# A change to a kernel

A Trainium2 kernel in raw Bass. Each change is traced through the code before it is run; then its result is given, and at the end why.

## The inputs

The reference program's inputs, by name, type and shape:

~~~text
x: float32 [6250, 128]
src: int32 [100000]
dst: int32 [100000]
edge_weight: float32 [100000]
L0_gnn_W_pre: float32 [128, 128]
L0_gnn_b_pre: float32 [128]
L0_gnn_W_conv: float32 [3, 128, 128]
L0_gnn_b_conv: float32 [3, 128]
L0_gnn_W_upd: float32 [3, 256, 128]
L0_gnn_b_upd: float32 [3, 128]
L1_gnn_W1: float32 [128, 128]
L1_gnn_b1: float32 [128]
L1_gnn_WA: float32 [128, 128]
L1_gnn_WB: float32 [4, 128]
L1_gnn_W2: float32 [128, 256]
L1_gnn_b2: float32 [128]
L2_gnn_W1: float32 [257, 128]
L2_gnn_b1: float32 [128]
L2_gnn_W2: float32 [128, 128]
L2_gnn_b2: float32 [128]
L2_gnn_U1: float32 [256, 128]
L2_gnn_c1: float32 [128]
L2_gnn_U2: float32 [128, 128]
L2_gnn_c2: float32 [128]
L3_gnn_W_msg: float32 [128, 128]
L3_gnn_b_msg: float32 [128]
L3_gnn_W_att: float32 [256, 1]
L3_gnn_b_att: float32 [1]
L3_gnn_W_ih: float32 [384, 128]
L3_gnn_b_ih: float32 [384]
L3_gnn_W_hh: float32 [384, 128]
L3_gnn_b_hh: float32 [384]
L3_gnn_gamma: float32 [128]
L3_gnn_beta: float32 [128]
~~~

## The kernel

This version passes the check below. Parts that the changes do not touch are left out, as marked.

~~~python
import concourse.bass as bass
from concourse import mybir
from contextlib import ExitStack
D = 128
N = 6250
E = 100000
P = 128
BLOCKS = -(-N // P)
NP_ = BLOCKS * P
TILES = -(-E // P)
GROUP = 4
RING = 16
SLOTS = -(-(TILES + BLOCKS - 1) // RING) * RING
SJ = -(-(SLOTS + GROUP) // P)
SPAD = SJ * P
TPAD = SJ * P
QUADS = SLOTS // GROUP
QPL = RING // GROUP
CREDIT = RING + GROUP
LOOPS = SLOTS // RING
CB = 7
CH = CB * P
CHUNKS = BLOCKS // CB
MIX = 4
BY_V = (0, 2)
LAG_O = 3
PARTS = 3
BANK_BLOCKS = 14
LAYERS = 3
ONES = 160
W_L1 = ONES + MIX
W_L3 = D + 4
EPS = 1e-5
FAR = -10000.0
LOW = -3.0e38
MATS_A0 = ["pre", "c0", "c1", "c2", "n0", "n1", "n2", "s0", "s1", "s2"]
MATS_A3 = ["msg", "ir", "iz", "in", "hr", "hz", "hn", "att_d"]
MATS_B = ["W1", "WA", "o_agg", "o_H", "W1s", "W1d", "W2", "U1h", "U1a", "U2"]
COLS = ["pre", "c0", "c1", "c2", "u0", "u1", "u2", "g_b1", "b2", "c1_", "att", "r", "z", "in", "hn", "r2", "z2", "gamma", "beta", "b1_"]
ROWS = ["pre", "o1", "o2", "msg"]
PRE = (("ln0", 0), ("pre_rows", 1))
# ... lines 42 to 46 left out
GRU = (("r", 0), ("z", 0), ("in", 0))
def in_steps(stages):
    return [(name, step - lag) for step in range(CHUNKS + max(lag for _, lag in stages)) for name, lag in stages if 0 <= step - lag < CHUNKS]
def one_by_one(*stages):
    return [(name, c) for name in stages for c in range(CHUNKS)]
BY_A = {"t_dl0", "t_dlL", "ln0", "pre_T", "xn0", "xn1", "xn2", "h0", "h1", "h2", "ln1", "H", "G", "meanT", "ln2", "u", "ln3", "ad", "hn", "r", "z"}
UNITS = [(name, 0) for name in ("off", "slot", "t_idx", "t_dl0", "t_dl", "t_dlL")] + in_steps(PRE) + one_by_one("pre_T")
for _l in range(LAYERS):
    UNITS += in_steps(L0_OUT[_l])
UNITS += in_steps(L1_IN) + [("sumT", 0), ("sumT", 1)] + one_by_one("meanT")
# ... lines 57 to 59 left out
EVAC = ["A" if name in BY_A else "V" for name, _ in UNITS]
UNIT = {unit_: u for u, unit_ in enumerate(UNITS)}
def evacs(u):
    return EVAC[:u + 1].count(EVAC[u])
PASSES = ["L0a", "L0b", "L0c", "L1", "L2", "L3"]
def gnn(nc, io, out, debug=None):
    fp32, i32, bf16 = mybir.dt.float32, mybir.dt.int32, mybir.dt.bfloat16
    DVE = mybir.EngineType.DVE
    ALU, ACT = mybir.AluOpType, mybir.ActivationFunctionType
    ctx = ExitStack()
    with ctx:
        def sb(name, shape, dt=fp32):
            return ctx.enter_context(nc.sbuf_tensor(name, shape, dt))
        def sem(name):
            return ctx.enter_context(nc.semaphore(name))
        def dram(name, shape, dt=fp32):
            return nc.dram_tensor(name, shape, dt)
        tab0 = [dram(f"tab_L0_{l}", [NP_, D]) for l in range(LAYERS)]
# ... lines 78 to 85 left out
        pl = sb("planes", [P, 6, NP_])
# ... lines 87 to 90 left out
        scaled = sb("scaled", [P, 4, MIX * P])
        idxT = sb("idxT", [P, SPAD], i32)
        idx_now = sb("idx_now", [P, 2, RING], i32)
        dlT = sb("dlT", [P, SPAD])
        dl0T = sb("dl0T", [P, SPAD])
        dlLT = sb("dlLT", [P, SPAD])
        blk = sb("blk", [1, SPAD], i32)
        cst = sb("cst", [P, 2 * P])
        slot_id = sb("slot_id", [P, SJ])
# ... lines 100 to 110 left out
        small = sb("small", [P, 10, SJ])
        fl = sb("fl", [P, SJ, 2], i32)
        fli = sb("fli", [P, SJ, 2], i32)
        flf = sb("flf", [P, SJ, 2])
        nt = sb("nt", [P, SJ, 2])
        tsi = sb("tsi", [P, SJ], i32)
        bsi = sb("bsi", [P, SJ], i32)
        ident, iota = cst[:, 0:P], cst[:, P:2 * P]
        A = lambda name: matA[:, MATS_A0.index(name), :]
        A3 = lambda name: matA[:, MATS_A3.index(name), :]
        B = lambda name: matB[:, MATS_B.index(name), :]
        col = lambda name: cols[:, COLS.index(name):COLS.index(name) + 1]
        over_blocks = lambda name, k: brow[:, ROWS.index(name), :].rearrange("p (o d) -> p o d", o=1).broadcast_to([P, k, D])
        ps = ctx.enter_context(nc.psum_tensor("ps", [P, 8, 512], fp32))
        flat = ps[:, :, :].rearrange("p b n -> p (b n)")
        unit = lambda u, n=CH: flat[:, (u % 4) * 1024:(u % 4) * 1024 + n]
        ld_first, ld_cst, ld_x, ld_wA, ld_wB, ld_misc = (sem(f"ld_{n}") for n in ("first", "cst", "x", "wA", "wB", "misc"))
        ld_slots = sem("ld_slots")
        st_slots = sem("st_slots")
        ld_blk = sem("ld_blk")
        tab_written = sem("tab_written")
        x_moved = sem("x_moved")
        maxed = sem("maxed")
# ... lines 134 to 137 left out
        dve_setup = sem("dve_setup")
        node_done = sem("node_done")
        out_A, out_V = sem("out_A"), sem("out_V")
        normed = sem("normed")
# ... lines 142 to 144 left out
        sel_ready = sem("sel_ready")
        mm_done = sem("mm_done")
        acc_done = sem("acc_done")
# ... lines 148 to 153 left out
        hid_out = sem("hid_out")
        hb_top, hb_mid, hb_low = sem("hb_top"), sem("hb_mid"), sem("hb_low")
        msg_done = sem("msg_done")
        msg_out = sem("msg_out")
        run_ready = sem("run_ready")
        runT_done = sem("runT_done")
        runT_out = sem("runT_out")
# ... lines 161 to 171 left out
        def free_banks(pe, u):
            if u >= 4:
                pe.wait_ge(out_sem[EVAC[u - 4]], evacs(u - 4))
        def await_out(eng, name, c):
            u = UNIT[name, c]
            eng.wait_ge(out_sem[EVAC[u]], evacs(u))
        def await_unit(eng, name, c):
            eng.wait_ge(node_done, UNIT[name, c] + 1)
        XP = {"L0": 5, "L1": 5, "L2": 1, "L3": 1}
        rows_view = lambda p, w=D: pl[:, p, :].rearrange("p (b d) -> p b d", d=w)
        wide = lambda p, w: pl[:, p:p + 2, :].rearrange("p a n -> p (a n)")[:, 0:BLOCKS * w].rearrange("p (b d) -> p b d", d=w)
        dram_rows = lambda t: t[:, :].rearrange("(b p) d -> p b d", p=P)
        iota_s = pl[:, 4, 0:SPAD]
        cmp = pl[:, 0, :].rearrange("p (k s) -> p k s", s=SPAD)
        got = pl[:, 1, 0:SJ * 4 * P].bitcast(i32).rearrange("p (j c e) -> p j c e", j=SJ, c=4)
        got_w = pl[:, 2, 0:SJ * P].rearrange("p (j e) -> p j e", j=SJ)
        gotf = pl[:, 3, 0:SJ * 4 * P].rearrange("p (j c e) -> p j c e", j=SJ, c=4)
        base = 4 * SJ * P
        tmpw = lambda n, k=1: pl[:, n, base:base + k * SJ * P]
        eq = tmpw(1).rearrange("p (j e) -> p j e", j=SJ)
        rr = pl[:, 2, SJ * P:2 * SJ * P].bitcast(bf16).rearrange("p (j c e) -> p j c e", j=SJ, c=2)
        dl0r = pl[:, 2, 3 * SJ * P:4 * SJ * P].rearrange("p (j e) -> p j e", j=SJ)
        dlLr = pl[:, 2, 4 * SJ * P:5 * SJ * P].rearrange("p (j e) -> p j e", j=SJ)
        dlr = pl[:, 2, 5 * SJ * P:6 * SJ * P].rearrange("p (j e) -> p j e", j=SJ)
        wpart = pl[:, 4, SPAD:SPAD + 2 * SJ * P].bitcast(bf16).rearrange("p (k j e) -> p k j e", k=4, j=SJ)
        rest = pl[:, 4, 3 * SPAD:4 * SPAD].rearrange("p (j e) -> p j e", j=SJ)
        upper, ones = (pl[:, 4, 4 * SPAD + k * P:4 * SPAD + (k + 1) * P] for k in range(2))
        cw = pl[0:1, 4, 5 * SPAD:5 * SPAD + 2 * D].rearrange("p (c d) -> p c d", c=2)
        cpart = pl[0:1, 4, 5 * SPAD + 2 * D:5 * SPAD + 4 * D].bitcast(bf16).rearrange("p (c d) -> p c d", c=4)[:, 0:3, :]
        mean = scaled[:, 0, 0:BLOCKS * MIX].rearrange("p (b m) -> p b m", m=MIX)
        mrest = scaled[:, 1, 0:BLOCKS * MIX].rearrange("p (b m) -> p b m", m=MIX)
        mpart = scaled[:, 2, 0:BLOCKS * PARTS * MIX // 2].bitcast(bf16).rearrange("p (b k m) -> p b k m", k=PARTS, m=MIX)
# ... lines 204 to 206 left out
        W_S = W_L1 - D
        SM = lambda i: small[:, i, :]
        srcf, dstf, dprevf, dnextf = (gotf[:, :, c, :] for c in range(4))
# ... lines 210 to 221 left out
        def used(p, s):
            return s + (CREDIT + p * SLOTS + 1)
        def added(p, s):
            return s + (CREDIT + p * (SLOTS + 1) + 2)
        def selected(p, q):
            return q + (p * (QUADS + 1) - (1 if p > 4 else 0) + 1)
        def blocks_at(engine, slot):
            return nc.values_load_multi_w_load_instructions(
                blk[0:1, bass.ds(slot, GROUP)], engines=[engine], min_val=0, max_val=NP_ - P,
                skip_runtime_bounds_check_because="the set-up clamps them")[1]
        def stages_of(it, q, lag):
            if isinstance(it, str):
                return q < lag
            return q >= lag if isinstance(it, int) else True
        @block.sync
        def _(sp):
# ... lines 238 to 243 left out
            sp.dma_start(matA[:, :, :], io["matsA0"]).then_inc(ld_wA, 16)
            sp.dma_start(cols[:, :], io["cols"]).then_inc(ld_misc, 16)
            sp.dma_start(side[:, :, :], io["side"]).then_inc(ld_misc, 16)
            sp.dma_start(brow[:, :, :], io["brow"].rearrange("(o r) d -> o r d", o=1).broadcast_to([P, len(ROWS), D])).then_inc(ld_misc, 16)
            sp.dma_start(pick[:, :, :], io["pick"]).then_inc(ld_misc, 16)
            sp.dma_start(cw[:, 0, :], io["w1c"]).then_inc(ld_misc, 16)
            sp.dma_start(matB[:, :, :], io["matsB"]).then_inc(ld_wB, 16)
            sp.wait_ge(dve_setup, 14)
            sp.dma_start(blk_d[:].rearrange("(j q) -> q j", q=P), bsi[:, :], allow_slow_non_contiguous=True).then_inc(st_slots, 16)
            sp.wait_ge(st_slots, 16)
            sp.dma_start(blk[0:1, :], blk_d[:].rearrange("(o s) -> o s", o=1)).then_inc(ld_blk, 16)
            sp.wait_ge(dve_setup, 23)
            for c in range(2):
                sp.dma_start(rows_d[c].rearrange("(j q) e -> q j e", q=P), rr[:, :, c, :]).then_inc(st_slots, 16)
            sp.wait_ge(dve_setup, 28)
            for k in range(9):
                sp.dma_start(w_d[k].rearrange("(j q) e -> q j e", q=P), wpart[:, k // 3]).then_inc(st_slots, 16)
            sp.wait_ge(dve_setup, 33)
            sp.dma_start(c_d[:, :].rearrange("(o c) d -> o c d", o=1), cpart[:, :, :]).then_inc(st_slots, 16)
            sp.wait_ge(st_slots, 16 * 13)
            for k in range(3):
                sp.dma_start(c9[3 * k:3 * k + 3, :], c_d[:, :]).then_inc(c_moved, 16)
            def table(stage, t, plane, w=D):
                both = pl[:, plane:plane + 2, :].rearrange("p a n -> p (a n)")
                for c in range(CHUNKS):
                    await_out(sp, stage, c)
                    sp.dma_start(dram_rows(t)[:, c * CB:(c + 1) * CB, :],
                                 both[:, c * CB * w:(c + 1) * CB * w].rearrange("p (b d) -> p b d", d=w)).then_inc(tab_written, 16)
            def stage_idx(p, it, h):
                sp.wait_ge(mm_done, used(p, it * RING - RING - 1))
                sp.dma_start(idx_now[:, h, :], idxT[:, bass.ds(it * RING, RING)]).then_inc(idx_ready[h], 16)
            def stage_all(p):
                with sp.Fori(0, LOOPS // 2) as i:
                    for h in range(2):
                        stage_idx(p, i * 2 + h, h)
            def load_rows(it, q):
                sp.wait_ge(run_ready, it * QPL + q + 1)
                s0 = it * RING + q * GROUP
                sp.dma_start(rowbc[:, q], rows_d[:, bass.ds(s0, GROUP), :].rearrange("(o c) g e -> o c (g e)", o=1).broadcast_to([P, 2, GROUP * P])
                             ).then_inc(rows_in[q], 16)
                sp.dma_start(w9[0:9, q, :], w_d[:, bass.ds(s0, GROUP), :].rearrange("k g e -> k (g e)")).then_inc(rows_in[q], 16)
            await_out(sp, "t_idx", 0)
            table("pre_rows", tab0[0], 3)
            stage_all(0)
            table("rows0", tab0[1], 3)
            stage_all(1)
# ... lines 290 to 359 left out
        def _(dve):
            chain = [0]
            def link(ins):
                chain[0] += 1
                ins.then_inc(dve_setup, 1)
                dve.wait_ge(dve_setup, chain[0])
            dve.wait_ge(ld_first, 16)
            link(dve.tensor_scalar(fli[:, :, :], fl[:, :, :], 7, None, ALU.arith_shift_right))
            link(dve.tensor_copy(flf[:, :, :], fli[:, :, :]))
            link(dve.memset(nt[:, :, :], 1.0))
            link(dve.scalar_tensor_tensor(nt[:, :, 1], flf[:, :, 1], 1.0, flf[:, :, 0], ALU.add, ALU.subtract))
            link(dve.tensor_tensor_scan(SM(0), nt[:, :, 0], nt[:, :, 1], 0.0, ALU.mult, ALU.add))
            link(dve.tensor_tensor(SM(1), SM(0), nt[:, :, 1], ALU.subtract))
            await_unit(dve, "off", 0)
            dve.tensor_copy(SM(2), unit(UNIT["off", 0], SJ)).then_inc(out_V, 1)
            dve.wait_ge(out_V, 1)
            dve.wait_ge(ld_cst, 64)
            for k in range(SJ):
                last = dve.tensor_scalar(cmp[:, k, :], iota_s, small[:, 2, k:k + 1], None, ALU.is_ge)
            link(last)
            await_unit(dve, "slot", 0)
            dve.tensor_copy(small[:, 3:5, :].rearrange("p c j -> p j c"), unit(UNIT["slot", 0], 2 * SJ).rearrange("p (j c) -> p j c", c=2)).then_inc(out_V, 1)
            dve.wait_ge(out_V, 2)
            link(dve.tensor_scalar(SM(5), SM(3), 1.0, None, ALU.subtract))
            link(dve.tensor_copy(tsi[:, :], SM(5)))
            dve.wait_ge(ld_slots, 32 * SJ)
            link(dve.tensor_copy(gotf, got))
            link(dve.tensor_scalar(bsi[:, :], got[:, :, 1, P - 1], 7, None, ALU.arith_shift_right))
            link(dve.tensor_tensor(SM(6), SM(4), bsi[:, :], ALU.subtract))
            link(dve.scalar_tensor_tensor(SM(7), slot_id[:, :], 1.0, SM(6), ALU.add, ALU.subtract))
            link(dve.tensor_scalar(bsi[:, :], SM(7), float(BLOCKS - 1), float(P), ALU.min, ALU.mult))
            link(dve.tensor_scalar(SM(8), SM(7), float(P), None, ALU.mult))
            first = small[:, 8:9, :].rearrange("p o j -> p j o").broadcast_to([P, SJ, P])
            link(dve.tensor_tensor(dlr, dstf, first, ALU.subtract))
            link(dve.tensor_tensor(eq, srcf, dstf, ALU.is_equal))
            link(dve.scalar_tensor_tensor(dl0r, eq, FAR, dlr, ALU.mult, ALU.add))
            link(dve.tensor_tensor(eq, dstf, dnextf, ALU.is_equal))
            link(dve.scalar_tensor_tensor(dlLr, eq, FAR, dlr, ALU.mult, ALU.add))
            link(dve.tensor_tensor(eq, dstf, dprevf, ALU.not_equal))
            link(dve.tensor_scalar(rr[:, :, 1, :], eq, LOW, None, ALU.mult))
            link(dve.tensor_copy(rr[:, :, 0, :], dlr))
            link(dve.tensor_copy(wpart[:, 0], got_w))
            link(dve.tensor_tensor(rest, got_w, wpart[:, 0], ALU.subtract))
            link(dve.tensor_copy(wpart[:, 1], rest))
            link(dve.tensor_tensor(rest, rest, wpart[:, 1], ALU.subtract))
            link(dve.tensor_copy(wpart[:, 2], rest))
            dve.wait_ge(ld_misc, 80)
            link(dve.tensor_copy(cpart[:, 0, :], cw[:, 0, :]))
            link(dve.tensor_tensor(cw[:, 1, :], cw[:, 0, :], cpart[:, 0, :], ALU.subtract))
            link(dve.tensor_copy(cpart[:, 1, :], cw[:, 1, :]))
            link(dve.tensor_tensor(cw[:, 1, :], cw[:, 1, :], cpart[:, 1, :], ALU.subtract))
            link(dve.tensor_copy(cpart[:, 2, :], cw[:, 1, :]))
            await_unit(dve, "t_idx", 0)
            dve.tensor_copy(idxT[:, :], unit(UNIT["t_idx", 0], SPAD)).then_inc(out_V, 1)
            await_unit(dve, "t_dl", 0)
            dve.tensor_copy(dlT[:, :], unit(UNIT["t_dl", 0], SPAD)).then_inc(out_V, 1)
            for s_, n_ in ((mm_done, CREDIT), (acc_done, CREDIT), (run_ready, QPL), (hid_out, QPL),
                           (msg_done, QPL), (msg_out, QPL), (runT_done, QPL), (runT_out, QPL), (maxed, QPL)):
                dve.sem_inc(s_, n_)
            def statistics(n, xp, c):
                for b in range(c * CB, (c + 1) * CB):
                    last = dve.bn_stats(st[:, b, :], rows_view(xp)[:, b, :])
                link(last)
                k = slice(c * CB, (c + 1) * CB)
                dve.tensor_tensor(stat[:, 0, k], st[:, k, 1], st[:, k, 4], ALU.add)
                dve.tensor_tensor(stat[:, 1, k], st[:, k, 1], st[:, k, 4], ALU.subtract)
                link(dve.tensor_tensor(stat[:, 2, k], st[:, k, 2], st[:, k, 5], ALU.add))
                dve.tensor_tensor(stat[:, 1, k], stat[:, 1, k], stat[:, 1, k], ALU.mult)
                dve.tensor_scalar(stat[:, 2, k], stat[:, 2, k], 1.0 / D, EPS, ALU.mult, ALU.add)
                link(dve.tensor_scalar(stat[:, 0, k], stat[:, 0, k], -0.5, None, ALU.mult))
                dve.scalar_tensor_tensor(stat[:, 2, k], stat[:, 1, k], 0.25, stat[:, 2, k], ALU.mult, ALU.add).then_inc(sqrt_in, 1)
            def scales(n, c):
                k = slice(c * CB, (c + 1) * CB)
                dve.wait_ge(sqrt_out, CHUNKS * n + c + 1)
                link(dve.reciprocal(stat[:, 4, k], stat[:, 3, k]))
                dve.tensor_tensor(stat[:, 1, k], stat[:, 0, k], stat[:, 4, k], ALU.mult).then_inc(scales_ready, 1)
            def rows_out(stage, c, plane, bias=None):
                await_unit(dve, stage, c)
                src = unit(UNIT[stage, c]).rearrange("p (b d) -> p b d", d=D)
                dst = rows_view(plane)[:, c * CB:(c + 1) * CB, :]
                if bias is None:
                    dve.tensor_copy(dst, src).then_inc(out_V, 1)
                else:
                    dve.tensor_tensor(dst, src, over_blocks(bias, CB), ALU.add).then_inc(out_V, 1)
            def wide_out(stage, c, plane, w, bias):
                both = wide(plane, w)
                await_unit(dve, stage, c)
                src = unit(UNIT[stage, c], CH).rearrange("p (b d) -> p b d", d=D)
                dst = both[:, c * CB:(c + 1) * CB, 0:D]
                if bias is None:
                    dve.tensor_copy(dst, src)
                else:
                    dve.tensor_tensor(dst, src, over_blocks(bias, CB), ALU.add)
                dve.tensor_copy(both[:, c * CB:(c + 1) * CB, D:D + 4],
                                unit(UNIT[stage, c], CH + 4 * CB)[:, CH:].rearrange("p (b d) -> p b d", d=4)).then_inc(out_V, 1)
            def add_chunk(stage, plane, c):
                await_unit(dve, stage, c)
                x = rows_view(plane)[:, c * CB:(c + 1) * CB, :]
                dve.tensor_tensor(x, x, unit(UNIT[stage, c]).rearrange("p (b d) -> p b d", d=D), ALU.add).then_inc(out_V, 1)
            def add_and_count(n, stage, plane, c):
                add_chunk(stage, plane, c)
                dve.wait_ge(out_V, evacs(UNIT[stage, c]))
                statistics(n, plane, c)
            def bias_x(src, dst, bias, c):
                return dve.tensor_tensor(rows_view(dst)[:, c * CB:(c + 1) * CB, :], rows_view(src)[:, c * CB:(c + 1) * CB, :],
                                         over_blocks(bias, CB), ALU.add)
            def one_hots(dl, t, first_slot):
                a = iota.rearrange("p (o n) -> p o n", o=1).broadcast_to([P, GROUP, P])
                b = dl[:, bass.ds(first_slot, GROUP)].rearrange("p (g o) -> p g o", o=1).broadcast_to([P, GROUP, P])
                return dve.tensor_tensor(onehot[:, t % 2], a, b, ALU.is_equal)
            def add_group(p, it, s, bank, ready):
                first = blocks_at(DVE, it * RING + s)
                ready()
                for g in range(GROUP):
                    dve.wait_ge(acc_done, added(p, it * RING + (s + g - 1)))
                    at = pl[:, 0, bass.ds(first[g], P)]
                    dve.tensor_tensor(at, at, ps[:, bank, g * P:(g + 1) * P], ALU.add).then_inc(acc_done, 1)
            def sum_pass(p, dl):
                if p:
                    dve.wait_ge(sel_ready, selected(p, -1))
                one_hots(dl, 0, 0).then_inc(sel_ready, 1)
                dve.memset(pl[:, 0, :], 0.0).then_inc(acc_done, 1)
                with dve.Fori(0, LOOPS) as i:
                    for q in range(QPL):
                        one_hots(dl, q + 1, i * RING + (q + 1) * GROUP).then_inc(sel_ready, 1)
                        add_group(p, i, q * GROUP, q % 2, lambda: dve.wait_ge(mm_done, used(p, i * RING + (q * GROUP + GROUP - 1))))
            dve.wait_ge(ld_x, 16)
            for c in range(CHUNKS):
                statistics(0, 5, c)
            for c in range(CHUNKS):
                scales(0, c)
            for c in range(CHUNKS):
                rows_out("pre_rows", c, 3, "pre")
            dve.wait_ge(ld_blk, 16)
            for l in range(LAYERS):
                sum_pass(l, dl0T)
                if l < LAYERS - 1:
                    for c in range(CHUNKS):
# ... lines 498 to 521 left out
            def scale_last(it, q, g):
                if g == 0:
                    dve.wait_ge(gathered[q % QPL], (it + q // QPL) * (16 * GROUP) + 16 * GROUP * (3 * LOOPS + 1))
                    dve.wait_ge(sel_ready, selected(3, it * QPL + q))
                s = (q % QPL) * GROUP + g
                dve.tensor_scalar(scaled[:, g, (MIX - 1) * P:MIX * P], onehot[:, q % 2, g, :], ring[:, s, D + MIX - 1:D + MIX], None,
                                  ALU.mult).then_inc(scaled_by_v, 1)
            def mix_step(it, q, more=True):
                one_hots(dlT, q + 1, it * RING + (q + 1) * GROUP).then_inc(sel_ready, 1)
                first = blocks_at(DVE, it * RING + q * GROUP)
                for g in range(GROUP):
                    s = q * GROUP + g
                    dve.wait_ge(mm_done, used(3, it * RING + s))
                    dve.wait_ge(acc_done, added(3, it * RING + s - 1))
                    at = pl[:, 0:MIX + 1, bass.ds(first[g], P)]
                    dve.tensor_tensor(at, at, flat[:, (s % 4) * 1024:(s % 4) * 1024 + (MIX + 1) * P].rearrange("p (m n) -> p m n", n=P),
                                      ALU.add).then_inc(acc_done, 1)
                    if more and g in BY_V:
                        scale_last(it, q + 1, g)
# ... lines 541 to 596 left out
            def transposed_one_hots(it, q):
                dve.wait_ge(mm_done, used(4, it * RING + q * GROUP - 2 * GROUP + GROUP - 1))
                dve.wait_ge(rows_in[q % QPL], (it + (q // QPL)) * 32 + 32)
                dve.tensor_scalar(selT[:, q % 2, :], rowbc[:, q % QPL, 0, :], slot_id[:, 0:1], None, ALU.is_equal).then_inc(st_ready, 1)
# ... lines 601 to 605 left out
            def max_step(it, q):
                at = LOOPS if isinstance(it, str) else it
                T = at * QPL + q
# ... lines 609 to 638 left out
            def weighted(it, q):
                dve.wait_ge(sig_ready, it * QPL + q + 1)
                for g in range(GROUP):
                    last = dve.scalar_tensor_tensor(onehot[:, q % 2, g, :], iota, dlT[:, bass.ds(it * RING + q * GROUP + g, 1)],
                                                    sig[:, q % 4, g * P:(g + 1) * P], ALU.is_equal, ALU.mult)
                last.then_inc(sel_ready, 1)
# ... lines 645 to 675 left out
        def _(act):
            act.wait_ge(ld_misc, 80)
            def out_chunk(stage, c, dst, func, bias=None, rows=P):
                await_unit(act, stage, c)
                if bias is None:
                    act.activation(dst, unit(UNIT[stage, c])[0:rows], func).then_inc(out_A, 1)
                else:
                    act.activation(dst, unit(UNIT[stage, c]), func, bias=col(bias)).then_inc(out_A, 1)
            await_unit(act, "t_dl0", 0)
            act.activation(dl0T[:, :], unit(UNIT["t_dl0", 0], SPAD), ACT.Copy).then_inc(out_A, 1)
            await_unit(act, "t_dlL", 0)
            act.activation(dlLT[:, :], unit(UNIT["t_dlL", 0], SPAD), ACT.Copy).then_inc(out_A, 1)
            def root(n, c):
                act.wait_ge(sqrt_in, CHUNKS * n + c + 1)
                act.activation(stat[:, 3, c * CB:(c + 1) * CB], stat[:, 2, c * CB:(c + 1) * CB], ACT.Sqrt).then_inc(sqrt_out, 1)
            def normalise(n, c, xp, yp):
                act.wait_ge(scales_ready, CHUNKS * n + c + 1)
                for b in range(c * CB, (c + 1) * CB):
                    last = act.activation(rows_view(yp)[:, b, :], rows_view(xp)[:, b, :], ACT.Relu,
                                          scale=stat[:, 4, b:b + 1], bias=stat[:, 1, b:b + 1])
                last.then_inc(normed, 1)
            for c in range(CHUNKS):
                root(0, c)
            for c in range(CHUNKS + 1):
                if c < CHUNKS:
                    normalise(0, c, 5, 3)
                if c == 0:
                    act.wait_ge(st_slots, 16 * 13)
                if c >= 1:
                    out_chunk("ln0", c - 1, chunk(4, c - 1), ACT.Copy)
            for c in range(CHUNKS):
                out_chunk("pre_T", c, chunk(2, c), ACT.Identity, "pre")
            for l in range(LAYERS):
                last_layer = l == LAYERS - 1
# ... lines 710 to 770 left out
            def max_step(it, q):
                at = LOOPS if isinstance(it, str) else it
                T = at * QPL + q
# ... lines 774 to 807 left out
            def attention(it, q):
                act.wait_ge(gathered[q % QPL], (it + q // QPL) * (16 * GROUP) + 16 * GROUP * (5 * LOOPS + 1))
                act.wait_ge(sel_ready, selected(5, it * QPL + q - 4))
                first = blocks_at(mybir.EngineType.Activation, it * RING + q * GROUP)
                for g in range(GROUP):
                    s = q * GROUP + g
                    last = act.activation(sig[:, q % 4, g * P:(g + 1) * P], pl[:, 5, bass.ds(first[g], P)], ACT.Sigmoid,
                                          bias=ring[:, s % RING, D:D + 1])
                last.then_inc(sig_ready, 1)
# ... lines 817 to 833 left out
        def _(pe):
# ... lines 835 to 837 left out
            pe.matmul(unit(u, SJ), upper, nt[:, :, 1], start=True, stop=False)
            pe.matmul(unit(u, SJ), ones, SM(1), start=False, stop=True).then_inc(node_done, 1)
            pe.wait_ge(dve_setup, 7)
            u = UNIT["slot", 0]
            for j in range(SJ):
                for k in range(SJ):
                    last = pe.matmul(unit(u, 2 * SJ)[:, 2 * j:2 * j + 2], cmp[:, k, j * P:(j + 1) * P], nt[:, k, :],
                                     start=(k == 0), stop=(k == SJ - 1))
            last.then_inc(node_done, 1)
            for name, src, after in (("t_idx", srcf, 10), ("t_dl0", dl0r, 18), ("t_dl", dlr, 20), ("t_dlL", dlLr, 20)):
                pe.wait_ge(dve_setup, after)
                u = UNIT[name, 0]
                free_banks(pe, u)
                for j in range(SJ):
                    last = pe.transpose(unit(u, SPAD)[:, j * P:(j + 1) * P], src[:, j, :], ident)
                last.then_inc(node_done, 1)
            def transposes(stage, c, plane, ready):
                u = UNIT[stage, c]
                free_banks(pe, u)
                ready()
                for b in range(CB):
                    last = pe.transpose(unit(u)[:, b * P:(b + 1) * P], block_of(plane, c * CB + b), ident)
                return last
            def transposed(stage, c, plane, ready):
                transposes(stage, c, plane, ready).then_inc(node_done, 1)
            def rows_of(stage, c, terms, ready, extra=None):
                u = UNIT[stage, c]
                free_banks(pe, u)
                ready()
                for b in range(CB):
                    for n, (plane, mat) in enumerate(terms):
                        last = pe.matmul(unit(u)[:, b * P:(b + 1) * P], block_of(plane, c * CB + b), mat,
                                         start=(n == 0), stop=(n == len(terms) - 1))
                if extra:
                    last = four_more(u, c, *extra)
                last.then_inc(node_done, 1)
            def four_more(u, c, plane, mat):
                for b in range(CB):
                    last = pe.matmul(unit(u, 1024)[:, CH + 4 * b:CH + 4 * b + 4], block_of(plane, c * CB + b), mat, start=True, stop=True)
                return last
            def product(stage, c, terms, ready):
                u = UNIT[stage, c]
                free_banks(pe, u)
                ready()
                for a, z in ((0, 512), (512, CH)):
                    for n, (mat, plane) in enumerate(terms):
                        last = pe.matmul(unit(u)[:, a:z], mat, chunk(plane, c)[:, a:z], start=(n == 0), stop=(n == len(terms) - 1))
                last.then_inc(node_done, 1)
            def settled(*stages):
                for stage in stages:
                    await_out(pe, stage, CHUNKS - 1)
            def sum_edges(p):
                with pe.Fori(0, LOOPS) as i:
                    for q in range(QPL):
                        pe.wait_ge(gathered[q], i * (16 * GROUP) + 16 * GROUP * (p * LOOPS + 1))
                        pe.wait_ge(sel_ready, selected(p, i * QPL + q))
                        pe.wait_ge(acc_done, added(p, i * RING + (q - 2) * GROUP + GROUP - 1))
                        for g in range(GROUP):
                            last = pe.matmul(ps[:, q % 2, g * P:(g + 1) * P], ring[:, q * GROUP + g, 0:D], onehot[:, q % 2, g, :], start=True, stop=True)
                        last.then_inc(mm_done, GROUP)
            pe.wait_ge(ld_wA, 16)
            for name, c in in_steps(PRE):
                if name == "ln0":
                    transposed(name, c, 3, lambda: pe.wait_ge(normed, c + 1))
                else:
                    rows_of(name, c, [(4, A("pre"))], lambda: await_out(pe, "ln0", c))
            for c in range(CHUNKS):
                product("pre_T", c, [(A("pre"), 4)], lambda: None)
            settled("pre_rows", "pre_T")
            for l in range(LAYERS):
                sum_edges(l)
                for name, c in in_steps(L0_OUT[l]):
                    if name[:2] == "xn":
                        product(name, c, [(A(f"c{l}"), 0)], lambda: pe.wait_ge(acc_done, added(l, SLOTS - 1)))
                    elif name[:1] == "h":
                        product(name, c, [(A(f"n{l}"), 1), (A(f"s{l}"), 2)], lambda: await_out(pe, f"xn{l}", c))
# ... lines 914 to 982 left out
            def max_step(it, q):
                at = LOOPS if isinstance(it, str) else it
                T = at * QPL + q
# ... lines 986 to 1044 left out
def lay_out(inputs):
# ... lines 1046 to 1052 left out
    src = np.concatenate([g["src"], np.zeros(pad, i32)])
# ... lines 1054 to 1060 left out
    io["cst"] = np.concatenate([
        np.eye(P), np.tile(a, (P, 1)), (a[:, None] < a[None, :]), np.ones((P, P)),
        a[:, None] + P * np.arange(SJ)[None, :], np.tile(np.arange(SPAD), (P, 1))], axis=1).astype(f)
# ... lines 1064 to 1078 left out
    io["pick"] = np.tile((np.arange(PARTS * MIX)[:, None, None] % MIX == np.arange(MIX)[None, :, None]).astype(f), (1, 1, P))
    io["w1c"] = np.ascontiguousarray(w1[2 * D:])
    return {k: np.ascontiguousarray(v) for k, v in io.items()}
def kernel(**inputs):
# ... lines 1083 to 1088 left out
    for name, a in lay_out(inputs).items():
        arrays[f"in_{name}"] = a
        io[name] = nc.dram_tensor(f"in_{name}", a.shape, _mybir.dt.from_np(a.dtype), kind="ExternalInput").ap()
    out = nc.dram_tensor("out_0", (NP_, D), _mybir.dt.from_np(_np.dtype("float32")), kind="ExternalOutput").ap()
# ... lines 1093 to 1096 left out
~~~

## The check

Each version is built for the chip and then run in the instruction-level simulator with its race detector on. The run must end, and the outputs must be finite and agree with the reference within bounds. A version can fail by a data race, a semaphore race, a deadlock, NaN or inf, wrong values, a read of memory that it has not written, or a refusal by the build. The simulator fills memory that was never written with NaN and refuses most reads of bytes that still belong to an earlier tile.

## Change 1, to the kernel above

~~~diff
--- before.py
+++ after.py
@@ -27,6 +27,7 @@
 PARTS = 3
 BANK_BLOCKS = 14
 LAYERS = 3
+LN_STEPS = 4 * CHUNKS
 ONES = 160
 W_L1 = ONES + MIX
 W_L3 = D + 4
@@ -50,7 +51,7 @@
 def one_by_one(*stages):
     return [(name, c) for name in stages for c in range(CHUNKS)]
 BY_A = {"t_dl0", "t_dlL", "ln0", "pre_T", "xn0", "xn1", "xn2", "h0", "h1", "h2", "ln1", "H", "G", "meanT", "ln2", "u", "ln3", "ad", "hn", "r", "z"}
-UNITS = [(name, 0) for name in ("off", "slot", "t_idx", "t_dl0", "t_dl", "t_dlL")] + in_steps(PRE) + one_by_one("pre_T")
+UNITS = [("off", 0), ("slot", 0)] + in_steps(PRE) + [(name, 0) for name in ("t_idx", "t_dl0", "t_dl", "t_dlL")] + one_by_one("pre_T")
 for _l in range(LAYERS):
     UNITS += in_steps(L0_OUT[_l])
 UNITS += in_steps(L1_IN) + [("sumT", 0), ("sumT", 1)] + one_by_one("meanT")
@@ -182,22 +183,21 @@
         wide = lambda p, w: pl[:, p:p + 2, :].rearrange("p a n -> p (a n)")[:, 0:BLOCKS * w].rearrange("p (b d) -> p b d", d=w)
         dram_rows = lambda t: t[:, :].rearrange("(b p) d -> p b d", p=P)
         iota_s = pl[:, 4, 0:SPAD]
-        cmp = pl[:, 0, :].rearrange("p (k s) -> p k s", s=SPAD)
+        cmp = pl[:, 0, 0:SJ * SPAD // 2].bitcast(bf16).rearrange("p (k s) -> p k s", s=SPAD)
+        nt_b = scaled[:, 2, 0:SJ].bitcast(bf16).rearrange("p (j c) -> p j c", c=2)
         got = pl[:, 1, 0:SJ * 4 * P].bitcast(i32).rearrange("p (j c e) -> p j c e", j=SJ, c=4)
         got_w = pl[:, 2, 0:SJ * P].rearrange("p (j e) -> p j e", j=SJ)
         gotf = pl[:, 3, 0:SJ * 4 * P].rearrange("p (j c e) -> p j c e", j=SJ, c=4)
-        base = 4 * SJ * P
-        tmpw = lambda n, k=1: pl[:, n, base:base + k * SJ * P]
-        eq = tmpw(1).rearrange("p (j e) -> p j e", j=SJ)
+        eq = pl[:, 1, 4 * SJ * P:5 * SJ * P].rearrange("p (j e) -> p j e", j=SJ)
         rr = pl[:, 2, SJ * P:2 * SJ * P].bitcast(bf16).rearrange("p (j c e) -> p j c e", j=SJ, c=2)
         dl0r = pl[:, 2, 3 * SJ * P:4 * SJ * P].rearrange("p (j e) -> p j e", j=SJ)
         dlLr = pl[:, 2, 4 * SJ * P:5 * SJ * P].rearrange("p (j e) -> p j e", j=SJ)
         dlr = pl[:, 2, 5 * SJ * P:6 * SJ * P].rearrange("p (j e) -> p j e", j=SJ)
-        wpart = pl[:, 4, SPAD:SPAD + 2 * SJ * P].bitcast(bf16).rearrange("p (k j e) -> p k j e", k=4, j=SJ)
-        rest = pl[:, 4, 3 * SPAD:4 * SPAD].rearrange("p (j e) -> p j e", j=SJ)
+        wpart = pl[:, 3, 4 * SJ * P:6 * SJ * P].bitcast(bf16).rearrange("p (k j e) -> p k j e", k=4, j=SJ)
+        rest = pl[:, 3, 6 * SJ * P:7 * SJ * P].rearrange("p (j e) -> p j e", j=SJ)
         upper, ones = (pl[:, 4, 4 * SPAD + k * P:4 * SPAD + (k + 1) * P] for k in range(2))
-        cw = pl[0:1, 4, 5 * SPAD:5 * SPAD + 2 * D].rearrange("p (c d) -> p c d", c=2)
-        cpart = pl[0:1, 4, 5 * SPAD + 2 * D:5 * SPAD + 4 * D].bitcast(bf16).rearrange("p (c d) -> p c d", c=4)[:, 0:3, :]
+        cw = scaled[0:1, 0, 0:2 * D].rearrange("p (c d) -> p c d", c=2)
+        cpart = scaled[0:1, 1, 0:2 * D].bitcast(bf16).rearrange("p (c d) -> p c d", c=4)[:, 0:3, :]
         mean = scaled[:, 0, 0:BLOCKS * MIX].rearrange("p (b m) -> p b m", m=MIX)
         mrest = scaled[:, 1, 0:BLOCKS * MIX].rearrange("p (b m) -> p b m", m=MIX)
         mpart = scaled[:, 2, 0:BLOCKS * PARTS * MIX // 2].bitcast(bf16).rearrange("p (b k m) -> p b k m", k=PARTS, m=MIX)
@@ -248,17 +248,17 @@
             sp.dma_start(pick[:, :, :], io["pick"]).then_inc(ld_misc, 16)
             sp.dma_start(cw[:, 0, :], io["w1c"]).then_inc(ld_misc, 16)
             sp.dma_start(matB[:, :, :], io["matsB"]).then_inc(ld_wB, 16)
-            sp.wait_ge(dve_setup, 14)
+            sp.wait_ge(dve_setup, LN_STEPS + 14)
             sp.dma_start(blk_d[:].rearrange("(j q) -> q j", q=P), bsi[:, :], allow_slow_non_contiguous=True).then_inc(st_slots, 16)
             sp.wait_ge(st_slots, 16)
             sp.dma_start(blk[0:1, :], blk_d[:].rearrange("(o s) -> o s", o=1)).then_inc(ld_blk, 16)
-            sp.wait_ge(dve_setup, 23)
+            sp.wait_ge(dve_setup, LN_STEPS + 23)
             for c in range(2):
                 sp.dma_start(rows_d[c].rearrange("(j q) e -> q j e", q=P), rr[:, :, c, :]).then_inc(st_slots, 16)
-            sp.wait_ge(dve_setup, 28)
+            sp.wait_ge(dve_setup, LN_STEPS + 28)
             for k in range(9):
                 sp.dma_start(w_d[k].rearrange("(j q) e -> q j e", q=P), wpart[:, k // 3]).then_inc(st_slots, 16)
-            sp.wait_ge(dve_setup, 33)
+            sp.wait_ge(dve_setup, LN_STEPS + 33)
             sp.dma_start(c_d[:, :].rearrange("(o c) d -> o c d", o=1), cpart[:, :, :]).then_inc(st_slots, 16)
             sp.wait_ge(st_slots, 16 * 13)
             for k in range(3):
@@ -282,8 +282,8 @@
                 sp.dma_start(rowbc[:, q], rows_d[:, bass.ds(s0, GROUP), :].rearrange("(o c) g e -> o c (g e)", o=1).broadcast_to([P, 2, GROUP * P])
                              ).then_inc(rows_in[q], 16)
                 sp.dma_start(w9[0:9, q, :], w_d[:, bass.ds(s0, GROUP), :].rearrange("k g e -> k (g e)")).then_inc(rows_in[q], 16)
+            table("pre_rows", tab0[0], 0)
             await_out(sp, "t_idx", 0)
-            table("pre_rows", tab0[0], 3)
             stage_all(0)
             table("rows0", tab0[1], 3)
             stage_all(1)
@@ -363,59 +363,6 @@
                 chain[0] += 1
                 ins.then_inc(dve_setup, 1)
                 dve.wait_ge(dve_setup, chain[0])
-            dve.wait_ge(ld_first, 16)
-            link(dve.tensor_scalar(fli[:, :, :], fl[:, :, :], 7, None, ALU.arith_shift_right))
-            link(dve.tensor_copy(flf[:, :, :], fli[:, :, :]))
-            link(dve.memset(nt[:, :, :], 1.0))
-            link(dve.scalar_tensor_tensor(nt[:, :, 1], flf[:, :, 1], 1.0, flf[:, :, 0], ALU.add, ALU.subtract))
-            link(dve.tensor_tensor_scan(SM(0), nt[:, :, 0], nt[:, :, 1], 0.0, ALU.mult, ALU.add))
-            link(dve.tensor_tensor(SM(1), SM(0), nt[:, :, 1], ALU.subtract))
-            await_unit(dve, "off", 0)
-            dve.tensor_copy(SM(2), unit(UNIT["off", 0], SJ)).then_inc(out_V, 1)
-            dve.wait_ge(out_V, 1)
-            dve.wait_ge(ld_cst, 64)
-            for k in range(SJ):
-                last = dve.tensor_scalar(cmp[:, k, :], iota_s, small[:, 2, k:k + 1], None, ALU.is_ge)
-            link(last)
-            await_unit(dve, "slot", 0)
-            dve.tensor_copy(small[:, 3:5, :].rearrange("p c j -> p j c"), unit(UNIT["slot", 0], 2 * SJ).rearrange("p (j c) -> p j c", c=2)).then_inc(out_V, 1)
-            dve.wait_ge(out_V, 2)
-            link(dve.tensor_scalar(SM(5), SM(3), 1.0, None, ALU.subtract))
-            link(dve.tensor_copy(tsi[:, :], SM(5)))
-            dve.wait_ge(ld_slots, 32 * SJ)
-            link(dve.tensor_copy(gotf, got))
-            link(dve.tensor_scalar(bsi[:, :], got[:, :, 1, P - 1], 7, None, ALU.arith_shift_right))
-            link(dve.tensor_tensor(SM(6), SM(4), bsi[:, :], ALU.subtract))
-            link(dve.scalar_tensor_tensor(SM(7), slot_id[:, :], 1.0, SM(6), ALU.add, ALU.subtract))
-            link(dve.tensor_scalar(bsi[:, :], SM(7), float(BLOCKS - 1), float(P), ALU.min, ALU.mult))
-            link(dve.tensor_scalar(SM(8), SM(7), float(P), None, ALU.mult))
-            first = small[:, 8:9, :].rearrange("p o j -> p j o").broadcast_to([P, SJ, P])
-            link(dve.tensor_tensor(dlr, dstf, first, ALU.subtract))
-            link(dve.tensor_tensor(eq, srcf, dstf, ALU.is_equal))
-            link(dve.scalar_tensor_tensor(dl0r, eq, FAR, dlr, ALU.mult, ALU.add))
-            link(dve.tensor_tensor(eq, dstf, dnextf, ALU.is_equal))
-            link(dve.scalar_tensor_tensor(dlLr, eq, FAR, dlr, ALU.mult, ALU.add))
-            link(dve.tensor_tensor(eq, dstf, dprevf, ALU.not_equal))
-            link(dve.tensor_scalar(rr[:, :, 1, :], eq, LOW, None, ALU.mult))
-            link(dve.tensor_copy(rr[:, :, 0, :], dlr))
-            link(dve.tensor_copy(wpart[:, 0], got_w))
-            link(dve.tensor_tensor(rest, got_w, wpart[:, 0], ALU.subtract))
-            link(dve.tensor_copy(wpart[:, 1], rest))
-            link(dve.tensor_tensor(rest, rest, wpart[:, 1], ALU.subtract))
-            link(dve.tensor_copy(wpart[:, 2], rest))
-            dve.wait_ge(ld_misc, 80)
-            link(dve.tensor_copy(cpart[:, 0, :], cw[:, 0, :]))
-            link(dve.tensor_tensor(cw[:, 1, :], cw[:, 0, :], cpart[:, 0, :], ALU.subtract))
-            link(dve.tensor_copy(cpart[:, 1, :], cw[:, 1, :]))
-            link(dve.tensor_tensor(cw[:, 1, :], cw[:, 1, :], cpart[:, 1, :], ALU.subtract))
-            link(dve.tensor_copy(cpart[:, 2, :], cw[:, 1, :]))
-            await_unit(dve, "t_idx", 0)
-            dve.tensor_copy(idxT[:, :], unit(UNIT["t_idx", 0], SPAD)).then_inc(out_V, 1)
-            await_unit(dve, "t_dl", 0)
-            dve.tensor_copy(dlT[:, :], unit(UNIT["t_dl", 0], SPAD)).then_inc(out_V, 1)
-            for s_, n_ in ((mm_done, CREDIT), (acc_done, CREDIT), (run_ready, QPL), (hid_out, QPL),
-                           (msg_done, QPL), (msg_out, QPL), (runT_done, QPL), (runT_out, QPL), (maxed, QPL)):
-                dve.sem_inc(s_, n_)
             def statistics(n, xp, c):
                 for b in range(c * CB, (c + 1) * CB):
                     last = dve.bn_stats(st[:, b, :], rows_view(xp)[:, b, :])
@@ -463,6 +410,67 @@
             def bias_x(src, dst, bias, c):
                 return dve.tensor_tensor(rows_view(dst)[:, c * CB:(c + 1) * CB, :], rows_view(src)[:, c * CB:(c + 1) * CB, :],
                                          over_blocks(bias, CB), ALU.add)
+            dve.wait_ge(ld_first, 16)
+            link(dve.tensor_scalar(fli[:, :, :], fl[:, :, :], 7, None, ALU.arith_shift_right))
+            link(dve.tensor_copy(flf[:, :, :], fli[:, :, :]))
+            link(dve.memset(nt[:, :, :], 1.0))
+            link(dve.scalar_tensor_tensor(nt[:, :, 1], flf[:, :, 1], 1.0, flf[:, :, 0], ALU.add, ALU.subtract))
+            link(dve.tensor_tensor_scan(SM(0), nt[:, :, 0], nt[:, :, 1], 0.0, ALU.mult, ALU.add))
+            link(dve.tensor_tensor(SM(1), SM(0), nt[:, :, 1], ALU.subtract))
+            await_unit(dve, "off", 0)
+            dve.tensor_copy(SM(2), unit(UNIT["off", 0], SJ)).then_inc(out_V, 1)
+            dve.wait_ge(out_V, 1)
+            dve.wait_ge(ld_cst, 64)
+            dve.tensor_copy(nt_b, nt[:, :, :])
+            for k in range(SJ):
+                last = dve.tensor_scalar(cmp[:, k, :], iota_s, small[:, 2, k:k + 1], None, ALU.is_ge)
+            link(last)
+            await_unit(dve, "slot", 0)
+            dve.tensor_copy(small[:, 3:5, :].rearrange("p c j -> p j c"), unit(UNIT["slot", 0], 2 * SJ).rearrange("p (j c) -> p j c", c=2)).then_inc(out_V, 1)
+            dve.wait_ge(out_V, 2)
+            link(dve.tensor_scalar(SM(5), SM(3), 1.0, None, ALU.subtract))
+            link(dve.tensor_copy(tsi[:, :], SM(5)))
+            dve.wait_ge(ld_x, 16)
+            for c in range(CHUNKS):
+                statistics(0, 5, c)
+            for c in range(CHUNKS):
+                scales(0, c)
+            dve.wait_ge(ld_slots, 32 * SJ)
+            link(dve.tensor_copy(gotf, got))
+            link(dve.tensor_scalar(bsi[:, :], got[:, :, 1, P - 1], 7, None, ALU.arith_shift_right))
+            link(dve.tensor_tensor(SM(6), SM(4), bsi[:, :], ALU.subtract))
+            link(dve.scalar_tensor_tensor(SM(7), slot_id[:, :], 1.0, SM(6), ALU.add, ALU.subtract))
+            link(dve.tensor_scalar(bsi[:, :], SM(7), float(BLOCKS - 1), float(P), ALU.min, ALU.mult))
+            link(dve.tensor_scalar(SM(8), SM(7), float(P), None, ALU.mult))
+            first = small[:, 8:9, :].rearrange("p o j -> p j o").broadcast_to([P, SJ, P])
+            link(dve.tensor_tensor(dlr, dstf, first, ALU.subtract))
+            link(dve.tensor_tensor(eq, srcf, dstf, ALU.is_equal))
+            link(dve.scalar_tensor_tensor(dl0r, eq, FAR, dlr, ALU.mult, ALU.add))
+            link(dve.tensor_tensor(eq, dstf, dnextf, ALU.is_equal))
+            link(dve.scalar_tensor_tensor(dlLr, eq, FAR, dlr, ALU.mult, ALU.add))
+            for c in range(CHUNKS):
+                rows_out("pre_rows", c, 0, "pre")
+            await_unit(dve, "t_idx", 0)
+            dve.tensor_copy(idxT[:, :], unit(UNIT["t_idx", 0], SPAD)).then_inc(out_V, 1)
+            await_unit(dve, "t_dl", 0)
+            dve.tensor_copy(dlT[:, :], unit(UNIT["t_dl", 0], SPAD)).then_inc(out_V, 1)
+            link(dve.tensor_tensor(eq, dstf, dprevf, ALU.not_equal))
+            link(dve.tensor_scalar(rr[:, :, 1, :], eq, LOW, None, ALU.mult))
+            link(dve.tensor_copy(rr[:, :, 0, :], dlr))
+            link(dve.tensor_copy(wpart[:, 0], got_w))
+            link(dve.tensor_tensor(rest, got_w, wpart[:, 0], ALU.subtract))
+            link(dve.tensor_copy(wpart[:, 1], rest))
+            link(dve.tensor_tensor(rest, rest, wpart[:, 1], ALU.subtract))
+            link(dve.tensor_copy(wpart[:, 2], rest))
+            dve.wait_ge(ld_misc, 80)
+            link(dve.tensor_copy(cpart[:, 0, :], cw[:, 0, :]))
+            link(dve.tensor_tensor(cw[:, 1, :], cw[:, 0, :], cpart[:, 0, :], ALU.subtract))
+            link(dve.tensor_copy(cpart[:, 1, :], cw[:, 1, :]))
+            link(dve.tensor_tensor(cw[:, 1, :], cw[:, 1, :], cpart[:, 1, :], ALU.subtract))
+            link(dve.tensor_copy(cpart[:, 2, :], cw[:, 1, :]))
+            for s_, n_ in ((mm_done, CREDIT), (acc_done, CREDIT), (run_ready, QPL), (hid_out, QPL),
+                           (msg_done, QPL), (msg_out, QPL), (runT_done, QPL), (runT_out, QPL), (maxed, QPL)):
+                dve.sem_inc(s_, n_)
             def one_hots(dl, t, first_slot):
                 a = iota.rearrange("p (o n) -> p o n", o=1).broadcast_to([P, GROUP, P])
                 b = dl[:, bass.ds(first_slot, GROUP)].rearrange("p (g o) -> p g o", o=1).broadcast_to([P, GROUP, P])
@@ -478,19 +486,15 @@
                 if p:
                     dve.wait_ge(sel_ready, selected(p, -1))
                 one_hots(dl, 0, 0).then_inc(sel_ready, 1)
+                if p == 0:
+                    dve.wait_ge(tab_written, 16 * CHUNKS)
                 dve.memset(pl[:, 0, :], 0.0).then_inc(acc_done, 1)
                 with dve.Fori(0, LOOPS) as i:
                     for q in range(QPL):
                         one_hots(dl, q + 1, i * RING + (q + 1) * GROUP).then_inc(sel_ready, 1)
                         add_group(p, i, q * GROUP, q % 2, lambda: dve.wait_ge(mm_done, used(p, i * RING + (q * GROUP + GROUP - 1))))
-            dve.wait_ge(ld_x, 16)
-            for c in range(CHUNKS):
-                statistics(0, 5, c)
-            for c in range(CHUNKS):
-                scales(0, c)
-            for c in range(CHUNKS):
-                rows_out("pre_rows", c, 3, "pre")
             dve.wait_ge(ld_blk, 16)
+            await_out(dve, "t_dlL", 0)
             for l in range(LAYERS):
                 sum_pass(l, dl0T)
                 if l < LAYERS - 1:
@@ -681,10 +685,6 @@
                     act.activation(dst, unit(UNIT[stage, c])[0:rows], func).then_inc(out_A, 1)
                 else:
                     act.activation(dst, unit(UNIT[stage, c]), func, bias=col(bias)).then_inc(out_A, 1)
-            await_unit(act, "t_dl0", 0)
-            act.activation(dl0T[:, :], unit(UNIT["t_dl0", 0], SPAD), ACT.Copy).then_inc(out_A, 1)
-            await_unit(act, "t_dlL", 0)
-            act.activation(dlLT[:, :], unit(UNIT["t_dlL", 0], SPAD), ACT.Copy).then_inc(out_A, 1)
             def root(n, c):
                 act.wait_ge(sqrt_in, CHUNKS * n + c + 1)
                 act.activation(stat[:, 3, c * CB:(c + 1) * CB], stat[:, 2, c * CB:(c + 1) * CB], ACT.Sqrt).then_inc(sqrt_out, 1)
@@ -698,11 +698,14 @@
                 root(0, c)
             for c in range(CHUNKS + 1):
                 if c < CHUNKS:
-                    normalise(0, c, 5, 3)
-                if c == 0:
-                    act.wait_ge(st_slots, 16 * 13)
+                    normalise(0, c, 5, 0)
                 if c >= 1:
                     out_chunk("ln0", c - 1, chunk(4, c - 1), ACT.Copy)
+            await_unit(act, "t_dl0", 0)
+            act.activation(dl0T[:, :], unit(UNIT["t_dl0", 0], SPAD), ACT.Copy).then_inc(out_A, 1)
+            await_unit(act, "t_dlL", 0)
+            act.activation(dlLT[:, :], unit(UNIT["t_dlL", 0], SPAD), ACT.Copy).then_inc(out_A, 1)
+            act.wait_ge(st_slots, 16 * 13)
             for c in range(CHUNKS):
                 out_chunk("pre_T", c, chunk(2, c), ACT.Identity, "pre")
             for l in range(LAYERS):
@@ -841,16 +844,9 @@
             u = UNIT["slot", 0]
             for j in range(SJ):
                 for k in range(SJ):
-                    last = pe.matmul(unit(u, 2 * SJ)[:, 2 * j:2 * j + 2], cmp[:, k, j * P:(j + 1) * P], nt[:, k, :],
+                    last = pe.matmul(unit(u, 2 * SJ)[:, 2 * j:2 * j + 2], cmp[:, k, j * P:(j + 1) * P], nt_b[:, k, :],
                                      start=(k == 0), stop=(k == SJ - 1))
             last.then_inc(node_done, 1)
-            for name, src, after in (("t_idx", srcf, 10), ("t_dl0", dl0r, 18), ("t_dl", dlr, 20), ("t_dlL", dlLr, 20)):
-                pe.wait_ge(dve_setup, after)
-                u = UNIT[name, 0]
-                free_banks(pe, u)
-                for j in range(SJ):
-                    last = pe.transpose(unit(u, SPAD)[:, j * P:(j + 1) * P], src[:, j, :], ident)
-                last.then_inc(node_done, 1)
             def transposes(stage, c, plane, ready):
                 u = UNIT[stage, c]
                 free_banks(pe, u)
@@ -898,9 +894,16 @@
             pe.wait_ge(ld_wA, 16)
             for name, c in in_steps(PRE):
                 if name == "ln0":
-                    transposed(name, c, 3, lambda: pe.wait_ge(normed, c + 1))
+                    transposed(name, c, 0, lambda: pe.wait_ge(normed, c + 1))
                 else:
                     rows_of(name, c, [(4, A("pre"))], lambda: await_out(pe, "ln0", c))
+            for name, src, after in (("t_idx", srcf, 10), ("t_dl0", dl0r, 18), ("t_dl", dlr, 20), ("t_dlL", dlLr, 20)):
+                pe.wait_ge(dve_setup, LN_STEPS + after)
+                u = UNIT[name, 0]
+                free_banks(pe, u)
+                for j in range(SJ):
+                    last = pe.transpose(unit(u, SPAD)[:, j * P:(j + 1) * P], src[:, j, :], ident)
+                last.then_inc(node_done, 1)
             for c in range(CHUNKS):
                 product("pre_T", c, [(A("pre"), 4)], lambda: None)
             settled("pre_rows", "pre_T")
~~~

### Trace

**Step 1. Hunks in order.** Sizes: BLOCKS=49, NP_=6272, SLOTS=832, SJ=7, SPAD=896, CHUNKS=7, CH=896.
- `LN_STEPS = 4 * CHUNKS` = 28, a new constant.
- `UNITS`: the four `t_*` units move behind the PRE units. PSUM units and evacuation counts shift.
- Views: `cmp` becomes bf16 in plane 0. `nt_b` is new in `scaled` row 2. `wpart` and `rest` move to plane 3, `cw` and `cpart` to `scaled` rows 0 and 1. `base` and `tmpw` go.
- SP: four `dve_setup` waits gain LN_STEPS. `table("pre_rows", ...)` reads plane 0 and precedes the `t_idx` wait.
- DVE: set-up moves below the helpers. LayerNorm statistics go after `tsi`, `pre_rows` after `dlLr`, and `idxT`/`dlT` before `rr`. Two waits are added before the first sums.
- ACT: normalise writes plane 0. The `t_dl0`/`t_dlL` copies and the `st_slots` wait come after `ln0`.
- PE: slot matmuls use `nt_b`, `ln0` reads plane 0, and the `t_*` transposes follow PRE.

**Step 2. Does LN_STEPS match the links?** `statistics` has three `link` calls (the last bn_stats, `stat[:, 2, k]`, `stat[:, 0, k]`) and `scales` has one. Seven chunks give 28. Counting the chain: six count steps, cmp=7, SM(5)=8, tsi=9, the LayerNorm steps 10 to 37, gotf=38=28+10. The second bsi is 42, dl0r 46, dlLr 48, `rr[:, :, 0, :]` 51, wpart 2 is 56, the last cpart 61. SP waits 42, 51, 56, 61; PE waits 38, 46, 48, 48. PE's wait for 7 lies before the insertion. Each printed wait names its intended producer. Waits in the left-out gpsimd part cannot be checked; `tsi` keeps number 9.

**Step 3. Units and evacuation order.** New numbers: off 0, slot 1, ln0,0 is 2, ln0,1 is 3, pre_rows,0 is 4, and so on alternately to ln0,6=13, pre_rows,5=14, pre_rows,6=15. Then t_idx 16, t_dl0 17, t_dl 18, t_dlL 19, pre_T 20 to 26. V order: off, slot, seven pre_rows, t_idx, t_dl; DVE's code increments `out_V` in that order. A order: seven ln0, t_dl0, t_dlL, pre_T; ACT's code agrees. So `evacs` means what it says, and the literal `out_V` 2 is still slot. Bank reuse: u=4 waits on off, u=8 on pre_rows,0, u=17 on ln0,6 (A count 7), u=20 on t_idx (V count 10). PE's issue order equals UNITS order, so `node_done` counts also match.

**Step 4. Can the moved blocks wait in a ring?** DVE `scales` waits for `sqrt_out`. ACT gives it after only `ld_misc` and `sqrt_in`, its earlier `t_dl0` wait being gone. DVE then waits for `ld_slots`, fed by gathers from `tsi` (issuing lines left out), computes up to dlLr, and evacuates pre_rows. PE may stall at u=8 until DVE evacuates pre_rows,0; DVE needs nothing from the stalled part, since unit 4 is already issued. PE reaches t_idx after pre_rows,6, and 38 through 48 have been posted by then. t_dlL needs the evacuation of pre_rows,6, which DVE performs before it waits for t_idx.

ACT's `st_slots` wait sits after t_dlL and needs SP, which needs `dve_setup` 61. DVE reaches 61 without ACT, because t_idx and t_dl need no pre_T. SP's table then needs only `out_V` up to 9. DVE's new `tab_written` 112 follows SP's path. Every chain ends.

**Step 5. Plane 0: cmp, normalised rows, pre_rows, sums.** cmp covers fp32 words 0 to 3135, i.e. 6272 bf16 = 7×896, an exact fit. Could ACT's `normalise(0, c, 5, 0)` overwrite cmp while the slot matmuls read it? ACT needs `scales_ready`, which DVE raises after `await_unit(dve, "slot", 0)`; that node_done is on the last slot matmul, and matmuls complete in program order. This closes it.

For chunk 0, pre_rows overwrites words 0 to 895, which transpose ln0,0 read. DVE waits for pre_rows,0 on the same PE queue, later than ln0,0. Chunk 6 is alike. ACT never normalises a chunk after its pre_rows. Then `memset(pl[:, 0, :])` against SP's seven table reads: `dve.wait_ge(tab_written, 16 * CHUNKS)` is 112, exactly seven DMAs. The printed next table (rows0) depends on results after that memset, so no other printed increment can fill the count.

**Step 6. Plane 4 without the early st_slots wait.** ACT's ln0 evacuation writes chunks of plane 4 before `st_slots`. What else lives there? `iota_s` in 0 to 895 was read by cmp before link 7; `upper`/`ones` from 3584 were read by the off matmuls. Both precede `scales_ready`. The DMA-read `wpart` and `cpart` have left the plane, so the removed early wait protected nothing that stays.

**Step 7. Planes 1, 2, 3.** gotf ends at word 3584 of plane 3; wpart spans 3584 to 5375, rest 5376 to 6271, ending at NP_. wpart holds 1792 words = 3584 bf16 = 4×896. eq in plane 1 has its former words after got. ACT's pre_T overwrites plane 2, holding rr and dl*r: `act.wait_ge(st_slots, 16 * 13)` counts 1+2+9+1=13 DMAs, all outstanding ones, and the PE reads come before pre_T's node_done. Later plane-3 rows follow layer sums that follow `settled("pre_rows", "pre_T")`, hence that same wait.

**Step 8. scaled as set-up space.** A row has 512 words. cw uses 256 of row 0; cpart uses 256 words of row 1 as 4×128 bf16, first three kept. nt_b takes seven words of row 2 = 14 bf16, shape [7,2]. They are disjoint. SP writes `cw[:, 0, :]`, and DVE waits `ld_misc` 80 before reading. The cpart DMA is in the 13 counted. The printed users of scaled belong to later layers.

**Step 9. bf16 slot matmuls.** Are the values exact? cmp is 0 or 1. nt is 1 and a block span plus one, at most about 50 for block indices 0 to 48, below bf16's 256 integer limit; padding values are in left-out `lay_out`. Accumulation is fp32 in PSUM, both operands are bf16 in SBUF, and the outputs are adjacent two-column groups finished one after another, so clearing the bank's bits does no harm. nt was linked at step 4 before the copy. Does step 7 cover nt_b? The copy is earlier on DVE, which the Trainium skill describes as strict FIFO, with a drain before the next op starts; the increment rides on the last of seven later comparisons. Covered.

**Step 10. Waits that moved past their readers.** `rows_out(..., "pre")` reads brow, yet DVE's own `wait_ge(ld_misc, 80)` now follows it. Is brow loaded? ACT waits `ld_misc` 80 first, its roots raise `sqrt_out`, and DVE's scales wait for all seven. The order is transitive, so the load precedes the read.

dl0T was formerly ordered through ACT's early copies and LayerNorm. Now `await_out(dve, "t_dlL", 0)` requires A count 9, covering both copies before one_hots. idxT is read by SP only after `await_out(sp, "t_idx", 0)`. x is awaited before statistics. ident was covered by set-up waits before PE's ln0.

**Step 11. Credits.** `sem_inc` comes later, but PE's sums need `sel_ready` 1 from a later one_hots, so printed producers still follow the credits. acc_done is 20+1=21 after the memset, equal to `added(0, -1)`. SP's first `used(0, -17)` is 4, met once the credits arrive.

**Step 12. Weighing.** No printed hazard survives. The riskiest new access is plane 0 reused as a DMA source just before the memset; `dve.wait_ge(tab_written, 16 * CHUNKS)` closes it. Next is brow, closed through `sqrt_out`. The remaining risk is a left-out absolute wait or use of a moved view. The forecast is that the check passes.

Verdict before the run: it passes the check (chance of passing: 86 in 100).

### Result

The version passed the check.

## Why change 1 passed

A near version failed with a data race:

~~~text
RaceCondition: Single-core race (core 0)
READ(dl0T) without proper synchronization with prior op WRITE(dl0T) which is Activation instruction #64, but this READ is only synchronized with Activation instructions through #63.
Prior Instruction I-4579 : ACT Activation wait:S[node_done]>=18 out=[dt.float32@dl0T_set:[[896, 128], [1, 896]]] in=[dt.float32@ps_set+1024:[[4096, 128], [1, 896]], 0, 1, 0] func=ActivationFunctionType.Copy  update:S[out_A]++1
[cut]
~~~

From that version to this one:

~~~diff
--- before.py
+++ after.py
@@ -495,4 +495,5 @@
                         add_group(p, i, q * GROUP, q % 2, lambda: dve.wait_ge(mm_done, used(p, i * RING + (q * GROUP + GROUP - 1))))
             dve.wait_ge(ld_blk, 16)
+            await_out(dve, "t_dlL", 0)
             for l in range(LAYERS):
                 sum_pass(l, dl0T)
~~~

The change most easily breaks at `dl0T`. Before it, ACT copied `t_dl0` and `t_dlL` ahead of every `root`, and DVE's `scales` waited on `sqrt_out`. That wait also ordered the first `one_hots(dl0T, ...)` behind both copies, without naming them. Now the copies follow ACT's 7 roots, 49 normalise activations and 7 `ln0` evacuations, so the `dl0T` copy is the 64th activation, and `sqrt_out` says nothing about it.

The near version's message fits. The writer waits `node_done>=18`, which is `t_dl0` as unit 17, reading PSUM at 17 % 4 = 1, offset 1024. The reader is ordered only through #63: PE's unit 17 waits for `out_A` 7, the evacuation of `ln0` chunk 6, and DVE gets that through `t_dl`. The message cuts off the reading instruction; it is likely the first `one_hots` of `sum_pass(0, dl0T)`.

`await_out(dve, "t_dlL", 0)` asks for `out_A` 9 (seven `ln0`, then `t_dl0`, then `t_dlL`), so it covers #64. The deciding rule comes from the code and the message: an order inherited from another engine's earlier instructions is lost when those move behind the signal. The skill agrees that engines synchronise only through semaphores.

On a chip. No chip run of this version is shown, and a pass in the simulator leaves that open.

The trace in hindsight. The forecast was right. Step 10 decided it: it names the old order through ACT's early copies and closes the read with "A count 9", which recounts correctly. Step 12 ranks plane 0 and brow as riskiest, but the near run broke at `dl0T`. One phrase is false: step 4, "DVE reaches 61 without ACT". DVE waits for `sqrt_out` 7, and the `t_dl` it awaits follows PE's unit 17, which waits for `out_A` 7; only ACT's work after that is not needed. The absence of a ring still holds. Step 2's gpsimd waits, step 9's padding values and step 12's moved views rested on left-out lines; the pass settles these for the simulator.

To carry over. When one engine's copies are moved behind the semaphore signal that used to follow them, list every reader on other engines that relied on that signal, and check that each now waits on a count that includes the moved copy.
